# A change to a kernel

A Trainium2 kernel in Tile. Each change is traced through the code before it is run; then its result is given, and at the end why.

## The inputs

From the reference program:

~~~python
kernel_name = 'mk_sandwich_d1_jaxref_r4_343e3b'
_drawn_inputs = setup_inputs
def setup_inputs(seed: int=0):
    np.random.seed(seed)
    _w = jnp.asarray
    def _L0_attn_setup():
        import jax, jax.numpy as jnp
        import numpy as np
        H = 16
        G = 4
        THETA = 10000.0
        def _rope(x, cos, sin):
            x0 = x[..., ::2]
            x1 = x[..., 1::2]
            r0 = x0 * cos - x1 * sin
            r1 = x0 * sin + x1 * cos
            return jnp.stack([r0, r1], axis=-1).reshape(x.shape)
        key = jax.random.key(seed)
        ks = jax.random.split(key, 5)
        B, S, D = (2, 512, 256)
        return {'x': jax.random.normal(ks[0], (B, S, D), jnp.float32), 'Wq': jax.random.normal(ks[1], (D, D), jnp.float32) * 0.02, 'Wk': jax.random.normal(ks[2], (D, D // G), jnp.float32) * 0.02, 'Wv': jax.random.normal(ks[3], (D, D // G), jnp.float32) * 0.02, 'Wo': jax.random.normal(ks[4], (D, D), jnp.float32) * 0.02}
    _L0_attn_in = _L0_attn_setup()
    def _L0_ffn_setup():
        import jax, jax.numpy as jnp
        import numpy as np
        THRESH_FACTOR = 0.7
        def ternary_quantize(w):
            delta = THRESH_FACTOR * jnp.mean(jnp.abs(w))
            return jnp.where(w > delta, 1.0, jnp.where(w < -delta, -1.0, 0.0)).astype(w.dtype)
        key = jax.random.key(seed)
        k1, k2, k3 = jax.random.split(key, 3)
        B, S, D_IN, D_OUT = (8, 1024, 256, 256)
        inp = {'input': jax.random.normal(k1, (B, S, D_IN), dtype=jnp.float32), 'weight': jax.random.normal(k2, (D_OUT, D_IN), dtype=jnp.float32) * (1.0 / np.sqrt(D_IN)), 'alpha': jnp.ones((1,), dtype=jnp.float32), 'bias': jax.random.normal(k3, (D_OUT,), dtype=jnp.float32) * (1.0 / np.sqrt(D_IN))}
        return inp
    _L0_ffn_in = _L0_ffn_setup()
    _d = {'L0_attn_x': _L0_attn_in['x'], 'L0_attn_Wq': _L0_attn_in['Wq'], 'L0_attn_Wk': _L0_attn_in['Wk'], 'L0_attn_Wv': _L0_attn_in['Wv'], 'L0_attn_Wo': _L0_attn_in['Wo'], 'L0_ffn_weight': _L0_ffn_in['weight'], 'L0_ffn_alpha': _L0_ffn_in['alpha'], 'L0_ffn_bias': _L0_ffn_in['bias']}
    _x0 = _d['L0_attn_x']
    _d['L0_attn_x'] = jax.random.normal(jax.random.fold_in(jax.random.key(seed), 1), (8, 1024, 256), dtype=_x0.dtype)
    del _x0
    return _d
def setup_inputs(seed=0):
    import zlib
    import numpy as np
    out = dict(_drawn_inputs(seed))
    spreads = {}
    factors = {'L0_attn_Wq': 3.738, 'L0_attn_Wk': 3.697, 'L0_ffn_bias': 8.0}
    for name, (base, spread) in spreads.items():
        noise = np.random.default_rng([zlib.crc32(name.encode()), seed]).standard_normal(out[name].shape)
        drawn = base * np.exp(spread * noise) if base else spread * noise
        out[name] = jnp.asarray(drawn.astype(out[name].dtype))
    for name, factor in factors.items():
        out[name] = (out[name] * factor).astype(out[name].dtype)
    return out
~~~

## The kernel

This version passes the check below.

~~~python
from contextlib import ExitStack
import concourse.bass as bass
import concourse.tile as tile
from concourse import mybir
from concourse.masks import make_identity
from concourse._compat import with_exitstack
F32 = mybir.dt.float32
F32R = mybir.dt.float32r
AF = mybir.ActivationFunctionType
ALU = mybir.AluOpType
AX = mybir.AxisListType
PSUM = bass.MemoryType.PSUM
DRAM = bass.MemoryType.DRAM
P = 128
H = 16
HKV = 4
G = H // HKV
HD = 16
UT = 4
UQ = UT * P
EPS = 1e-5
THRESH_FACTOR = 0.7
@with_exitstack
def kernel_body(
    ctx: ExitStack,
    tc: tile.TileContext,
    x: bass.AP,
    w_q: bass.AP,
    w_k: bass.AP,
    w_v: bass.AP,
    w_o: bass.AP,
    ffn_w: bass.AP,
    alpha: bass.AP,
    bias: bass.AP,
    cos_q: bass.AP,
    sin_q: bass.AP,
    cos_k: bass.AP,
    sin_k: bass.AP,
    cos_kt: bass.AP,
    sin_kt: bass.AP,
    out: bass.AP,
):
    nc = tc.nc
    B, S, D = x.shape
    DK = HKV * HD
    ROT = D + DK
    QKV = ROT + DK
    ND = D // P
    NK = S // P
    UPB = S // UQ
    NU = B * UPB
    NROW = 3 * HD
    SPU = G * NK
    NSTEP = NU * SPU
    LEAD, START = 11, 10
    const = ctx.enter_context(tc.tile_pool(name="const", bufs=1))
    xp = ctx.enter_context(tc.tile_pool(name="xp", bufs=2))
    small = ctx.enter_context(tc.tile_pool(name="small", bufs=4))
    work = ctx.enter_context(tc.tile_pool(name="work", bufs=2))
    qkp = ctx.enter_context(tc.tile_pool(name="qkp", bufs=1))
    ep = ctx.enter_context(tc.tile_pool(name="ep", bufs=4))
    avp = ctx.enter_context(tc.tile_pool(name="avp", bufs=5))
    tailp = ctx.enter_context(tc.tile_pool(name="tailp", bufs=1))
    dram = ctx.enter_context(tc.tile_pool(name="dram", bufs=3, space=DRAM))
    ps_mx = ctx.enter_context(tc.tile_pool(name="ps_mx", bufs=2, space=PSUM))
    ps_e = ctx.enter_context(tc.tile_pool(name="ps_e", bufs=3, space=PSUM))
    ps_av = ctx.enter_context(tc.tile_pool(name="ps_av", bufs=1, space=PSUM))
    def load_x(u, tag, bufs):
        b, half = divmod(u, UPB)
        t = xp.tile([P, UT, D], F32, tag=tag, name=f"{tag}_{u}", bufs=bufs)
        src = x[b, half * UQ : (half + 1) * UQ, :].rearrange("(t p) d -> p t d", p=P)
        for ts in (slice(0, 2), slice(2, 4)) if u == 0 else (slice(0, 4),):
            nc.sync.dma_start(out=t[:, ts, :], in_=src[:, ts, :])
        return t
    x_sb = {0: load_x(0, "x", 2)}
    ident = const.tile([P, P], F32, name="ident")
    make_identity(nc, ident)
    mhalf = const.tile([P, 2], F32, name="mhalf")
    nc.gpsimd.memset(mhalf, -0.5)
    fill = const.tile([32, 2, P], F32, name="fill")
    for i, value in enumerate((0.0, -1.0)):
        nc.gpsimd.memset(fill[:, i, :], value)
    ident_r = const.tile([P, P], F32R, name="ident_r")
    nc.scalar.copy(ident_r, ident)
    wqkv = tailp.tile([P, ND, QKV], F32, tag="hl0", name="wqkv")
    for src, lo, n in ((w_q, 0, D), (w_k, D, DK), (w_v, ROT, DK)):
        nc.sync.dma_start(
            out=wqkv[:, :, lo : lo + n], in_=src.rearrange("(c p) n -> p c n", p=P)
        )
    cos_q_sb, sin_q_sb = (const.tile([P, S], F32, name=f"{n}_q_sb") for n in ("cos", "sin"))
    cos_k_sb = const.tile([P, NK, DK // 2], F32, name="cos_k_sb")
    sin_k_sb = const.tile([P, NK, DK], F32, name="sin_k_sb")
    nc.sync.dma_start(out=cos_k_sb, in_=cos_k)
    nc.sync.dma_start(out=sin_k_sb, in_=sin_k)
    fill_d = dram.tile([2, 32 * P], F32, tag="fill", name="fill_d", bufs=1)
    for half in range(UPB):
        tok = slice(half * UQ, (half + 1) * UQ)
        nc.sync.dma_start(out=cos_q_sb[:, tok], in_=cos_q[:, tok])
        nc.sync.dma_start(out=sin_q_sb[:, tok], in_=sin_q[:, tok])
        if half == 0:
            nc.sync.dma_start(out=fill_d.rearrange("i (p c) -> p i c", p=32), in_=fill)
            x_sb[1] = load_x(1, "x", 2)
    cos_kt_sb, sin_kt_sb = (const.tile([P, UPB, P], F32, name=f"{n}_kt_sb") for n in ("cos", "sin"))
    nc.sync.dma_start(out=cos_kt_sb, in_=cos_kt)
    nc.sync.dma_start(out=sin_kt_sb, in_=sin_kt)
    bias_bc = const.tile([P, D], F32, name="bias_bc")
    nc.sync.dma_start(out=bias_bc, in_=bias.partition_broadcast(P))
    alpha_bc = const.tile([P, 1], F32, name="alpha_bc")
    nc.sync.dma_start(out=alpha_bc, in_=alpha.partition_broadcast(P))
    k_st, v_aug, q_st = [], [], []
    for i in range(2):
        q_st.append(const.tile([P, G, 2, UQ], F32R, name=f"q_st{i}"))
    for i in range(3):
        k_st.append(const.tile([P, 2, S], F32R, name=f"k_st{i}"))
        v_aug.append(const.tile([P, NK, HKV, 32], F32, name=f"v_aug{i}"))
    def fill_rows(st, value, lo, n):
        width = st.shape[1] * st.shape[2] * (st.shape[3] if len(st.shape) > 3 else 1)
        for a in range(2):
            dst = st[64 * a + lo : 64 * a + lo + n].bitcast(F32)
            nc.sync.dma_start(
                out=dst.rearrange("p j c t -> p (j c t)" if len(st.shape) > 3 else "p c t -> p (c t)"),
                in_=fill_d[value : value + 1, 0:width].to_broadcast([n, width]),
            )
    def fill_constant_parts(i):
        if i > 0:
            fill_rows(k_st[i], 1, NROW, 64 - NROW)
        nc.gpsimd.memset(v_aug[i], 1.0)
    def split_hi(eng, hi, src):
        if eng is nc.gpsimd:
            eng.tensor_scalar(hi, src, 1.0, 0.0, ALU.mult, ALU.add)
        else:
            nc.scalar.copy(hi, src)
    def split_lo(eng, lo, src, hi):
        eng.tensor_tensor(lo, src, hi.bitcast(F32), ALU.subtract)
    def split(eng, hi, lo, src, hi_eng=None):
        split_hi(hi_eng or eng, hi, src)
        split_lo(eng, lo, src, hi)
    def parts_of(w, name):
        return [const.tile(list(w.shape), F32R, name=name + l) for l in "hl"]
    def by_pairs(w):
        return w[:, :, :D].rearrange("p c (m e) -> p c e m", e=2)
    def by_place(w):
        return w[:, :, :D].rearrange("p c (e m) -> p c e m", e=2)
    spare = [1]
    def psum(shape, name, dtype=F32):
        if spare[0]:
            spare[0] += 1
            if spare[0] % 5 < 2:
                return ps_mx.tile(shape, dtype, tag="sm", name=name)
        return ps_e.tile(shape, dtype, tag="se", name=name)
    wt = const.tile([P, ND, D], F32R, name="wt")
    ffn = {}
    def measure():
        ffn["ones"] = work.tile([P, P], F32, tag="qt", name="ones")
        nc.gpsimd.memset(ffn["ones"], 1.0)
        ffn["w"] = tailp.tile([P, ND, D], F32, tag="a0", name="fw")
        nc.sync.dma_start(out=ffn["w"], in_=ffn_w.rearrange("(c p) d -> p c d", p=P))
    def add_up():
        part = ffn["part"] = small.tile([P, 1], F32, tag="part", name="part")
        nc.vector.tensor_reduce(part, ffn["w"], AX.XY, ALU.add, apply_absolute_value=True)
    def threshold():
        tot = psum([P, 1], "tot")
        nc.tensor.matmul(tot, ffn["ones"], ffn["part"], start=True, stop=True)
        delta = ffn["delta"] = small.tile([P, 2], F32, tag="delta", name="delta")
        for i, sign in enumerate((1.0, -1.0)):
            nc.scalar.mul(delta[:, i : i + 1], tot, sign / (D * D))
    def ternarize():
        fw, delta = ffn["w"], ffn["delta"]
        nc.gpsimd.tensor_scalar(delta, delta, THRESH_FACTOR, 0.0, ALU.mult, ALU.add)
        up = ffn["up"] = tailp.tile([P, ND, D], F32, tag="a1", name="up")
        down = tailp.tile([P, ND, D], F32, tag="x10", name="down")
        nc.gpsimd.tensor_scalar(up, fw, delta[:, 0:1], None, ALU.is_gt)
        nc.gpsimd.tensor_scalar(down, fw, delta[:, 1:2], None, ALU.is_lt)
        nc.gpsimd.tensor_tensor(up, up, down, ALU.subtract)
    def transpose_ternary():
        pt = psum([P, ND, D], "pt_w")
        for oc in range(ND):
            for dc in range(ND):
                nc.tensor.transpose(
                    pt[:, dc, oc * P : (oc + 1) * P], ffn["up"][:, oc, dc * P : (dc + 1) * P], ident
                )
        nc.scalar.copy(wt, pt)
    def ln_stats(src):
        n = src.shape[1]
        mv = small.tile([P, 2, 2], F32, tag="mv", name="mv")[:, :n]
        st = small.tile([P, 2, 6], F32, tag="bnst", name="bnst")
        for t in range(n):
            nc.vector.bn_stats(st[:, t, :], src[:, t, :])
        for t in range(n):
            nc.vector.bn_aggr(mv[:, t, :], st[:, t, :])
        sc = small.tile([P, 2, 2], F32, tag="lnsc", name="lnsc")[:, :, :n]
        nc.gpsimd.tensor_scalar(sc[:, 1, :], mv[:, :, 1], EPS, 1.0, ALU.add, ALU.mult)
        nc.gpsimd.tensor_tensor(sc[:, 1, :], sc[:, 1, :], mhalf[:, :n], ALU.pow)
        nc.gpsimd.tensor_scalar(sc[:, 0, :], mv[:, :, 0], -1.0, 0.0, ALU.mult, ALU.add)
        return mv, sc
    def ln_apply(eng, dst, src, stats):
        mv, sc = stats
        for t in range(src.shape[1]):
            if eng is nc.scalar:
                eng.activation(dst[:, t, :], src[:, t, :], AF.Identity, bias=sc[:, 0, t : t + 1])
                eng.mul(dst[:, t, :], dst[:, t, :], sc[:, 1, t : t + 1])
                continue
            eng.tensor_scalar(
                dst[:, t, :],
                src[:, t, :],
                sc[:, 0, t : t + 1] if eng is nc.gpsimd else mv[:, t, 0:1],
                sc[:, 1, t : t + 1],
                ALU.add if eng is nc.gpsimd else ALU.subtract,
                ALU.mult,
            )
    def transposed(src, tag, name, copy=nc.scalar.copy):
        pt = psum([P, ND, 2 * P], f"pt_{name}", F32R)
        for t in range(2):
            for c in range(ND):
                nc.tensor.transpose(
                    pt[:, c, t * P : (t + 1) * P], src[:, t, c * P : (c + 1) * P], ident_r
                )
        dst = work.tile([P, ND, 2 * P], F32R, tag=tag, name=name)
        copy(dst, pt.bitcast(F32))
        return dst
    TERMS = ((0, 0), (0, 1), (1, 0))
    def chunk(part, c):
        return part[c] if isinstance(part, list) else part[:, c]
    def product(out, left, right, terms=TERMS):
        steps = [(i, j, c) for i, j in terms for c in range(ND)]
        for k, (i, j, c) in enumerate(steps):
            nc.tensor.matmul(
                out, chunk(left[i], c), chunk(right[j], c), start=(k == 0), stop=(k == len(steps) - 1)
            )
    def columns(parts, lo, n=P):
        return [part[:, :, lo : lo + n] for part in parts]
    def rotate(eng, x, cos, sin, t2):
        for dst, table in ((t2, sin), (x, cos)):
            eng.tensor_tensor(dst, x, table.unsqueeze(1).to_broadcast(list(x.shape)), ALU.mult)
        eng.tensor_tensor(x[:, 0], x[:, 0], t2[:, 1], ALU.subtract)
        eng.tensor_tensor(x[:, 1], x[:, 1], t2[:, 0], ALU.add)
    dq = {}
    class Project:
        def __init__(self, u, eng):
            self.u, self.eng = u, eng
            self.b, self.half = divmod(u, UPB)
            self.xt, self.sc, self.hl = {}, {}, {}
            self.q_rot = None
            if u not in (1, 2):
                xn = qkp.tile([P, UT, D], F32, tag="xn", name=f"xn_{u}", bufs=2)
                xs = qkp.tile([P, 2, UT, D], F32R, tag="hl", name=f"xs_{u}")
                self.xn = [xn[:, 2 * p : 2 * p + 2, :] for p in range(2)]
                self.xs = [xs[:, :, 2 * p : 2 * p + 2, :] for p in range(2)]
            else:
                self.xn = [
                    tailp.tile([P, 2, D], F32, tag=f"xn{p}", name=f"xn_{u}_{p}") for p in range(2)
                ]
                self.xs = [
                    ep.tile([P, 2, 2, D], F32R, tag="e", name=f"xs_{u}_{p}") for p in range(2)
                ]
        def stats(self, p):
            self.sc[p] = ln_stats(x_sb[self.u][:, 2 * p : 2 * p + 2, :])
        def norm(self, p, eng=None):
            src = x_sb[self.u][:, 2 * p : 2 * p + 2, :]
            ln_apply(eng or self.eng, self.xn[p], src, self.sc[p])
        def hi(self, p, eng=None):
            split_hi(eng or self.eng, self.xs[p][:, 0], self.xn[p])
        def lo(self, p, eng=None):
            split_lo(eng or self.eng, self.xs[p][:, 1], self.xn[p], self.xs[p][:, 0])
        def begin(self, p):
            self.stats(p)
            self.norm(p)
            self.hi(p)
            self.lo(p)
        def x(self, p, l):
            self.xt[p, l] = transposed(self.xs[p][:, l], f"xt{l}", f"xt{l}_{self.u}_{p}")
        def kv(self, p):
            if p == 0:
                self.pkv = psum([P, UQ], f"pkv_{self.u}")
            xt = [self.xt[p, l] for l in range(2)]
            product(self.pkv[:, self.tokens(p)], columns(wqkv_s, D, 2 * DK), xt)
            if p == 1:
                self.kv_t = qkp.tile([P, UQ], F32, tag="kv_t", name=f"kv_t_{self.u}")
                nc.scalar.copy(self.kv_t, self.pkv)
        def v(self):
            lo = 0 if self.u < 2 else DK
            pt = psum([P, UT, P], f"ptv_{self.u}")
            for t in range(UT):
                src = self.kv_t[lo:, t * P : (t + 1) * P]
                nc.tensor.transpose(pt[:, t, lo:], src, ident[lo:, lo:])
            if lo == 0:
                self.k_rot = qkp.tile([P, UT, DK], F32, tag="k_rot", name=f"k_rot_{self.u}")
                nc.scalar.copy(self.k_rot, pt[:, :, :DK])
            if self.u == 0:
                self.split_q(0, (0,))
            nc.scalar.copy(
                v_aug[self.b % 3][:, self.half * UT : (self.half + 1) * UT, :, 0:HD],
                pt[:, :, DK:].rearrange("p t (r d) -> p t r d", d=HD),
            )
        def rotate_k(self, eng=None):
            eng, ts = eng or self.eng, slice(self.half * UT, (self.half + 1) * UT)
            rot = self.k_rot
            t2 = work.tile([P, UT, DK], F32, tag="t2k", name=f"t2k_{self.u}", bufs=1)
            for e in range(2):
                eng.tensor_tensor(
                    t2[:, :, e::2], rot[:, :, 1 - e :: 2], sin_k_sb[:, ts, e::2], ALU.mult
                )
            pairs = rot.rearrange("p t (i e) -> p t i e", e=2)
            cos = cos_k_sb[:, ts].unsqueeze(3).to_broadcast([P, UT, DK // 2, 2])
            eng.tensor_tensor(pairs, pairs, cos, ALU.mult)
            eng.tensor_tensor(rot, rot, t2, ALU.add)
        def split_k(self, eng=None):
            self.k_parts = qkp.tile([P, UT, 2, DK], F32R, tag="k_parts", name=f"ks_{self.u}")
            hi, lo = (self.k_parts[:, :, l] for l in range(2))
            split(eng or self.eng, hi, lo, self.k_rot, nc.scalar)
        def k(self):
            pt = psum([P, UQ], f"ptk_{self.u}", F32R)
            for t in range(UT):
                nc.tensor.transpose(
                    pt[:, t * P : (t + 1) * P],
                    self.k_parts[:, t].rearrange("p l d -> p (l d)"),
                    ident_r,
                )
            self.hl["k"] = qkp.tile([P, UQ], F32R, tag="hlk", name=f"hlk_{self.u}", bufs=2)
            nc.scalar.copy(self.hl["k"], pt.bitcast(F32))
        def kv_and_dram(self):
            u = self.u
            for p in range(2):
                self.kv(p)
            d_k = dram.tile([DK, UQ], F32, tag="d_k", name=f"d_k_{u}")
            nc.sync.dma_start(out=d_k, in_=self.kv_t[:DK])
            self.k_rot = qkp.tile([P, 2, P], F32, tag="k_rot", name=f"k_rot_{u}")
            src = d_k.rearrange("(m e) (g t) -> e g m t", e=2, t=P)
            for e in range(2):
                nc.sync.dma_start(out=self.k_rot[:, e, :], in_=src[e])
        def kt(self):
            rotate(
                self.eng, self.k_rot, cos_kt_sb[:, self.half], sin_kt_sb[:, self.half],
                work.tile([P, 2, P], F32, tag="t2k", name=f"t2k_{self.u}", bufs=1),
            )
            hl = qkp.tile([P, 2, 2, P], F32R, tag="k_parts", name=f"ks_{self.u}")
            split(self.eng, hl[:, 0], hl[:, 1], self.k_rot)
            dk = self.dk = dram.tile([2, DK, UQ], F32, tag="dk", name=f"dk_{self.u}")
            dst = dk.rearrange("l (m e) (g t) -> l e g m t", e=2, t=P)
            for l in range(2):
                for e in range(2):
                    nc.sync.dma_start(out=dst[l, e], in_=hl[:, l, e, :].bitcast(F32))
            self.stack_keys()
        def q_product(self, p):
            if self.q_rot is None:
                self.q_rot = qkp.tile([P, 2, UQ], F32, tag="xn", name=f"q_rot_{self.u}", bufs=2)
            pq = psum([P, 2, 2 * P], f"pq_{self.u}_{p}")
            for e in range(2):
                product(pq[:, e], columns(wqkv_s, e * P), [self.xt[p, l] for l in range(2)])
            nc.scalar.copy(self.q_rot[:, :, self.tokens(p)], pq)
        def tokens(self, p):
            return slice(2 * p * P, 2 * (p + 1) * P)
        def rotate_q(self, p, eng=None):
            eng = eng or self.eng
            ts = slice(self.half * UQ + 2 * p * P, self.half * UQ + 2 * (p + 1) * P)
            rot = self.q_rot[:, :, self.tokens(p)]
            t2 = work.tile([P, 2, 2 * P], F32, tag="t2", name=f"t2_{self.u}_{p}")
            rotate(eng, rot, cos_q_sb[:, ts], sin_q_sb[:, ts], t2)
        def split_q(self, p, parts=(0, 1), eng=None, hi_eng=None):
            if "q" not in self.hl:
                self.hl["q"] = qkp.tile([P, 2, 2, UQ], F32R, tag="hl", name=f"hlq_{self.u}")
            eng, src = eng or self.eng, self.q_rot[:, :, self.tokens(p)]
            hi, lo = (self.hl["q"][:, l, :, self.tokens(p)] for l in range(2))
            if 0 in parts:
                split_hi(hi_eng or eng, hi, src)
            if 1 in parts:
                split_lo(eng, lo, src, hi)
        def q(self, p):
            self.q_product(p)
            self.rotate_q(p)
            self.split_q(p)
        def q_to_dram(self):
            dq[self.u] = dram.tile([2, D, UQ], F32, tag="dq", name=f"dq_{self.u}")
            rows = dq[self.u].rearrange("l (b c i e) t -> l c b i (e t)", c=2, e=2, i=HD // 2)
            for l in range(2):
                for c in range(2):
                    src = self.hl["q"][64 * c : 64 * (c + 1), l].rearrange("p e t -> p (e t)")
                    nc.sync.dma_start(out=rows[l, c], in_=src.bitcast(F32))
        def stack_keys(self):
            keys = slice(self.half * UQ, (self.half + 1) * UQ)
            src = self.dk.rearrange("l (r a d) t -> a l d r t", a=2, d=HD)
            for a in range(2):
                for band, l in enumerate((0, 0, 1)):
                    row = 64 * a + HD * band
                    nc.sync.dma_start(
                        out=k_st[self.b % 3][row : row + HD, :, keys].bitcast(F32), in_=src[a, l]
                    )
    def row_pickers():
        sel = q_st[1].rearrange("p j c t -> p (j c t)")[:, : 4 * G * P]
        nc.vector.memset(sel.bitcast(F32), 0.0)
        sel = sel.rearrange("p (l e j x) -> p l e j x", l=2, e=2, j=G)
        selk = tailp.tile([P, 2, P], F32R, tag="hl1", name="selk")
        nc.vector.memset(selk.bitcast(F32), 0.0)
        half = small.tile([P, P // 2], F32, tag="half", name="half", bufs=1)
        nc.vector.tensor_tensor(half, ident[:, : P // 2], ident[:, P // 2 :], ALU.add)
        eye = half.rearrange("p (a j d) -> p j a d", a=2, j=G)
        for e in range(2):
            for band, l in enumerate((0, 1, 0)):
                rows = sel[:, l, e].rearrange("p j (a b d e) -> p j a b d e", a=2, e=2, d=HD // 2)
                nc.vector.tensor_copy(rows[:, :, :, band, :, e], eye)
        eye = ident.rearrange("p (l r a d) -> p l r a d", l=2, r=2, a=2)
        for band, l in enumerate((0, 0, 1)):
            rows = selk.rearrange("p r (a b d) -> p r a b d", a=2, d=HD)
            nc.vector.tensor_copy(rows[:, :, :, band, :], eye[:, l])
        shift = const.tile([P, 1], F32, name="shift")
        rows = ident.rearrange("p (a d) -> p a d", a=2)[:, :, NROW:]
        nc.vector.tensor_reduce(shift, rows, AX.XY, ALU.add)
        nc.vector.tensor_scalar(shift, shift, -1.0, None, ALU.mult)
        return sel, selk, shift
    class PickRows:
        def __init__(self, sels):
            self.sel, self.selk, self.shift = sels
        def k(self, u, r):
            ps = psum([P, UQ], f"pk_{u}_{r}")
            nc.tensor.matmul(ps, self.selk[:, r], projects[u].hl["k"], start=True, stop=True)
            nc.scalar.activation(
                k_st[0][:, r, u * UQ : (u + 1) * UQ], ps, AF.Identity, bias=self.shift
            )
        def q(self, j, c, p=None):
            tok = slice(0, UQ) if p is None else slice(2 * p * P, 2 * (p + 1) * P)
            ps = psum([P, UQ], f"pqs_{j}_{c}")[:, tok]
            rows = slice(64 * c, 64 * (c + 1))
            for k, (l, e) in enumerate(((0, 0), (0, 1), (1, 0), (1, 1))):
                nc.tensor.matmul(
                    ps,
                    self.sel[rows, l, e, j, :],
                    projects[0].hl["q"][rows, l, e, tok],
                    start=(k == 0),
                    stop=(k == 3),
                )
            copy = nc.vector.tensor_copy if j == p == 0 else nc.scalar.copy
            copy(q_st[0][:, j, c, tok], ps)
    def stack_queries(u):
        for a in range(2):
            for band, l in enumerate((0, 1, 0)):
                row = 64 * a + HD * band
                nc.sync.dma_start(
                    out=q_st[u % 2][row : row + HD].bitcast(F32),
                    in_=dq[u][l].rearrange("(a j c d) t -> a d j c t", c=ND, a=2, j=G)[a],
                )
        fill_rows(q_st[u % 2], 0, NROW, 64 - NROW if u == 1 else 2)
    mx = {}
    def block_queries(i, r2=slice(None)):
        u, j = divmod(i, G)
        if u < NU - 1:
            return q_st[u % 2][:, j, r2, :]
        return q_st[u % 2][:, :, r2, j * P : (j + 1) * P]
    def max_half(k, r2):
        i, m = divmod(k, NK)
        u = i // G
        ch, t = divmod(m, UT)
        queries = block_queries(i, r2)
        queries = queries[:, t * P : (t + 1) * P] if u < NU - 1 else queries[:, t]
        ks = k_st[(u // UPB) % 3]
        if m == 0 and r2 == 0:
            mx[i] = small.tile([P, 2, UT, 2, 2], F32, tag="mx", name=f"mx_{i}")
        sc = ps_mx.tile([P, 2, 512], F32, tag="sm", name=f"sm_{i}_{m}_{r2}")
        for a in range(2):
            rows = slice(64 * a, 64 * a + 64)
            nc.tensor.matmul(
                sc[:, a, :],
                queries[rows],
                ks[rows, r2, ch * 512 : (ch + 1) * 512],
                start=True,
                stop=True,
            )
            yield
        nc.vector.tensor_reduce(mx[i][:, ch, t, :, r2], sc, AX.X, ALU.max)
    mhl = {}
    def shift_split(i):
        m = mx.pop(i)
        mc = small.tile([P, UT, 2, 2], F32, tag="mc", name=f"mc_{i}")
        nc.vector.tensor_tensor(mc, m[:, 0], m[:, 1], ALU.max)
        hl = mhl[i] = small.tile([P, 2, 2, 2 * UT], F32R, tag="mhl", name=f"mhl_{i}")
        order = "(r t)" if i // G < NU - 1 else "(t r)"
        hi, lo = (hl[:, :, l].rearrange(f"p a {order} -> p t a r", r=2) for l in range(2))
        nc.vector.tensor_copy(hi, mc)
        nc.vector.tensor_tensor(lo, mc, hi.bitcast(F32), ALU.subtract)
    def shift_rows(i):
        hl = mhl.pop(i)
        pm = psum([8 * UT, P], f"pm_{i}", F32R)
        nc.tensor.transpose(pm, hl.rearrange("p a l x -> p (a l x)"), ident_r)
        mh = work.tile([8 * UT, P], F32, tag="mh", name=f"mh_{i}")
        nc.scalar.copy(mh, pm.bitcast(F32))
        n = 4 * UT
        for a in range(2):
            row = 64 * a + NROW
            dst = block_queries(i)[row : row + 2].bitcast(F32)
            if len(dst.shape) == 4:
                dst = dst.rearrange("l j c t -> l (j c) t")
            nc.sync.dma_start(out=dst, in_=mh[n * a : n * a + n, :])
    es, av_ps, av_sb, d_av = {}, {}, {}, {}
    def exp_half(n, r2):
        i, kt = divmod(n, NK)
        ks = k_st[(i // G // UPB) % 3]
        queries = block_queries(i, r2)
        e = es[n, r2] = ep.tile([P, 2, 512], F32, tag="e", name=f"e_{i}_{kt}_{r2}")
        late = n + LEAD >= NSTEP
        if late:
            sc2 = ps_mx.tile([P, 2, 512], F32, tag="sm", name=f"se_{i}_{kt}_{r2}")
        for a in range(2):
            rows = slice(64 * a, 64 * a + 64)
            if late:
                sc = sc2[:, a, :]
            else:
                sc = ps_e.tile([P, 512], F32, tag="se", name=f"se_{i}_{kt}_{r2}_{a}")
            nc.tensor.matmul(
                sc if len(queries.shape) == 2 else sc.rearrange("p (j t) -> p j t", j=G),
                ks[rows, r2, kt * P : (kt + 1) * P],
                queries[rows],
                start=True,
                stop=True,
            )
            if not late:
                nc.scalar.activation(e[:, a, :], sc, AF.Exp, scale=1.0 / D**0.5)
            yield
        if late:
            nc.scalar.activation(e, sc2, AF.Exp, scale=1.0 / D**0.5)
    def av_step(n):
        i, kt = divmod(n, NK)
        u, j = divmod(i, G)
        va = v_aug[(u // UPB) % 3]
        if kt == 0:
            av_ps[0] = ps_av.tile([P, UQ], F32, tag="av", name=f"av_{i}")
        e = [es.pop((n, r2)) for r2 in range(2)]
        for r in (1, 2, 3, 0):
            nc.tensor.matmul(
                av_ps[0][32 * r : 32 * r + 32, :],
                va[:, kt, r, :],
                e[r // 2][:, r % 2, :],
                start=(kt == 0),
                stop=(kt == NK - 1),
            )
    def av_out(i):
        u, j = divmod(i, G)
        a = av_sb[u, j] = avp.tile([P, UQ], F32, tag="avsb", name=f"avsb_{i}")
        if i < NU * G - 1:
            nc.scalar.copy(a, av_ps[0])
        else:
            half = UQ // 2
            nc.scalar.copy(a[:, :half], av_ps[0][:, :half])
            nc.vector.tensor_copy(a[:, half:], av_ps[0][:, half:])
        if u < NU - 1:
            if j == 0:
                d_av[u] = dram.tile([H, 32, UQ], F32, tag="d_av", name=f"d_av_{u}")
            nc.sync.dma_start(out=d_av[u][HKV * j : HKV * (j + 1)], in_=a)
    class Tail:
        width = 2
        def __init__(self, u):
            self.u = u
            self.xr = load_x(u, "xr", 1)
            self.a, self.on, self.hl, self.xt, self.x1, self.sc = {}, {}, {}, {}, {}, {}
        def new(self, what, p):
            shape, dtype = ([P, 2, 2, D], F32R) if what == "hl" else ([P, 2, D], F32)
            return tailp.tile(shape, dtype, tag=f"{what}{p}", name=f"{what}_{self.u}_{p}")
        def eng(self, p):
            return nc.gpsimd
        def copy(self, p):
            return nc.scalar.copy
        def tiles(self, p):
            return slice(self.width * p, self.width * (p + 1))
        def fetch(self):
            for c in range(2):
                self.on[c] = self.new("xn", c)
                nc.sync.dma_start(
                    out=self.on[c].rearrange("p t d -> p (t d)"),
                    in_=d_av[self.u][8 * c : 8 * c + 8, 0:HD, :],
                )
            self.den = small.tile([P, UQ // 8], F32, tag="den", name=f"den_{self.u}", bufs=1)
            nc.sync.dma_start(
                out=self.den, in_=d_av[self.u][:, HD, :].rearrange("i (g t) -> i g t", g=8)
            )
        def invert(self):
            nc.vector.reciprocal(self.den, self.den)
            d_rec = dram.tile([2, 2 * HKV, UQ], F32, tag="d_rec", name=f"d_rec_{self.u}")
            nc.sync.dma_start(
                out=d_rec.rearrange("c i (g t) -> (c i g) t", g=8), in_=self.den
            )
            for c in range(2):
                self.a[c] = self.new("a", c)
                nc.sync.dma_start(
                    out=self.a[c].rearrange("p t d -> p (t d)"),
                    in_=d_rec[c].unsqueeze(1).to_broadcast([2 * HKV, HD, UQ]),
                )
        def o(self, c):
            nc.gpsimd.tensor_tensor(self.on[c], self.on[c], self.a[c], ALU.mult)
            self.split(c)
        def heads(self, t):
            tok = slice(t * P, (t + 1) * P)
            return [
                [self.hl[c][:, l].rearrange("p t d -> p (t d)")[:, tok] for c in range(2)]
                for l in range(2)
            ]
        def split(self, p):
            hl = self.hl[p] = self.new("hl", p)
            if self.eng(p) is nc.gpsimd:
                split_hi(nc.gpsimd, hl[:, 0], self.on[p])
            else:
                self.copy(p)(hl[:, 0], self.on[p])
            split_lo(self.eng(p), hl[:, 1], self.on[p], hl[:, 0])
        def x(self, p, l):
            self.xt[p, l] = transposed(self.hl[p][:, l], f"ot{l}", f"ot{l}_{self.u}_{p}")
        def attn(self, p):
            pa = psum([P, self.width, D], f"pa_{self.u}_{p}")
            for t in range(self.width):
                product(pa[:, t, :], self.heads(self.width * p + t), wo_s)
            self.a[p] = self.new("a", p)
            self.copy(p)(self.a[p], pa)
        def add(self, p):
            x1 = self.x1[p] = self.new("x1", p)
            ln_apply(self.eng(p), x1, self.a[p], self.sc[p])
            self.eng(p).tensor_tensor(x1, x1, self.xr[:, self.tiles(p), :], ALU.add)
        def norm(self, p):
            self.on[p] = self.new("xn", p)
            ln_apply(self.eng(p), self.on[p], self.x1[p], self.sc[p])
        def stats_a(self, p):
            self.sc[p] = ln_stats(self.a[p])
            self.add(p)
        def stats_x(self, p):
            self.sc[p] = ln_stats(self.x1[p])
            self.norm(p)
            self.split(p)
        def stats_f(self, p):
            self.sc[p] = ln_stats(self.a[p])
            self.end(p)
        def ffn(self, p):
            eng = self.eng(p)
            pf = psum([P, self.width, D], f"pf_{self.u}_{p}")
            for t in range(self.width):
                xt = columns([self.xt[p, l] for l in range(2)], t * P)
                product(pf[:, t, :], xt, [wt], ((0, 0), (1, 0)))
            f = self.a[p] = self.new("a", p)
            bias = bias_bc.unsqueeze(1).to_broadcast([P, self.width, D])
            if eng is nc.gpsimd:
                nc.scalar.activation(f, pf, AF.Identity, scale=alpha_bc)
                eng.tensor_tensor(f, f, bias, ALU.add)
            else:
                eng.scalar_tensor_tensor(f, pf, alpha_bc, bias, ALU.mult, ALU.add)
        def end(self, p):
            u, f = self.u, self.a[p]
            ln_apply(self.eng(p), f, f, self.sc[p])
            self.eng(p).tensor_tensor(f, self.x1[p], f, ALU.add)
            b, half = divmod(u, UPB)
            tiles = out[b, half * UQ : (half + 1) * UQ, :].rearrange("(t p) d -> p t d", p=P)
            nc.sync.dma_start(out=tiles[:, self.tiles(p), :], in_=f)
    class LastTail(Tail):
        width = 1
        def __init__(self, u):
            super().__init__(u)
            self.xn = qkp.tile([P, UT, D], F32, tag="xn", name="xn_last", bufs=2)
        def new(self, what, p):
            i = (B - 3) % 3 if what == "x1" else (B - 2) % 3
            if what == "xn":
                return self.xn[:, p : p + 1]
            if what == "hl":
                tile = k_st[i][:, p // 2, (p % 2) * 2 * D : (p % 2 + 1) * 2 * D]
                return tile.rearrange("p (l t d) -> p l t d", l=2, t=1)
            return v_aug[i][:, 2 * p : 2 * p + 2].rearrange("p t r d -> p (t r d)").unsqueeze(1)
        def eng(self, p):
            return nc.vector if p else nc.gpsimd
        def copy(self, p):
            return nc.vector.tensor_copy if p == 1 else nc.scalar.copy
        def heads(self, t):
            return [self.xt[t, l] for l in range(2)]
        def n(self, t):
            pt = psum([P, G, HKV, 32], f"po_{self.u}_{t}")
            for j in range(G):
                nc.tensor.transpose(
                    pt[:, j].rearrange("p r d -> p (r d)"),
                    av_sb[self.u, t][:, j * P : (j + 1) * P],
                    ident,
                )
            if self.eng(t) is nc.gpsimd:
                po = work.tile([P, G, HKV, 32], F32, tag="qt", name=f"pos_{self.u}_{t}")
                nc.scalar.copy(po, pt)
                pt = po
            rec = small.tile([P, G, HKV], F32, tag="rec", name=f"rec_{self.u}_{t}")
            nc.vector.reciprocal(rec, pt[:, :, :, HD])
            self.on[t] = self.new("xn", t)
            nc.vector.tensor_tensor(
                self.on[t][:, 0, :].rearrange("p (j r d) -> p j r d", r=HKV, d=HD),
                pt[:, :, :, 0:HD],
                rec.unsqueeze(3).to_broadcast([P, G, HKV, HD]),
                ALU.mult,
            )
            self.split(t)
        def o(self, p):
            xt = transposed(self.hl[p][:, :, 0, :], "ot0", f"ot_{self.u}_{p}", self.copy(p))
            for l in range(2):
                self.xt[p, l] = xt[:, :, l * P : (l + 1) * P]
        x = o
        def sa(self, p):
            self.sc[p] = ln_stats(self.a[p])
        sf = sa
        def sx(self, p):
            self.sc[p] = ln_stats(self.x1[p])
        def warm(self, n):
            for _ in range(n):
                nc.tensor.matmul(self.junk, ident_r, k_st[1][:, 0, :UQ], start=True, stop=True)
    todo = {}
    def at(step, f, *args):
        assert step >= -START
        todo.setdefault(step, []).append((f, args))
    projects, tails = {}, {}
    def begin_project(u):
        projects[u] = Project(u, nc.gpsimd)
    def begin_tail(u):
        tails[u] = Tail(u) if u < NU - 1 else LastTail(u)
    def part(of, u, name, *args):
        getattr(of[u], name)(*args)
    wo_s = []
    def prepare_wo():
        wo = tailp.tile([P, ND, D], F32, tag="hl1", name="wo")
        rows = w_o.rearrange("(r c h d) n -> h r d c n", r=HKV, c=2, h=2)
        for i in range(2 * HKV):
            nc.sync.dma_start(out=wo[HD * i : HD * (i + 1)], in_=rows[i // HKV, i % HKV])
        wo_s.extend(parts_of(wo, "wo"))
        split(nc.gpsimd, *wo_s, wo)
    def load(u):
        x_sb[u] = load_x(u, "x", 2)
    P_PARTS = (
        (26, "begin", 0), (33, "x", 0, 0), (34, "x", 0, 1), (42, "begin", 1), (44, "x", 1, 0),
        (47, "x", 1, 1), (49, "kv_and_dram"), (51, "q", 0), (52, "kt"), (53, "v"), (55, "q", 1),
        (57, "q_to_dram"),
    )
    L_PARTS = (
        (12, "n", 0), (13, "o", 0), (15, "attn", 0), (16, "stats_a", 0), (19, "stats_x", 0),
        (21, "n", 1), (22, "x", 0), (23, "o", 1), (23, "ffn", 0), (24, "attn", 1),
        (25, "stats_a", 1), (25, "stats_f", 0), (26, "n", 2), (27, "stats_x", 1), (28, "o", 2),
        (29, "attn", 2), (29, "x", 1), (30, "stats_a", 2), (30, "ffn", 1), (31, "stats_f", 1),
    )
    FIRST = (45, 49, 50, 51, 55, 56, 57, 61, 60, 59, 63, 64)
    T_PARTS = (
        (1, "fetch"), (6, "invert"), (7, "o", 0), (8, "o", 1), (10, "attn", 0), (13, "attn", 1),
        (13, "stats_a", 0), (17, "stats_a", 1), (19, "stats_x", 0), (23, "stats_x", 1),
        (24, "x", 0, 0), (25, "x", 0, 1), (26, "ffn", 0), (27, "x", 1, 0), (29, "x", 1, 1),
        (31, "ffn", 1), (31, "stats_f", 0), (33, "stats_f", 1),
    )
    warm = []
    def keep_warm(n):
        for _ in range(n):
            nc.tensor.matmul(warm[0], ident_r, sels[0][:, 0, 0], start=True, stop=True)
    x_parts = [("x", p, l) for p in range(2) for l in range(2)]
    pick = lambda name, *args: getattr(picks[0], name)(*args)
    def first(name, *args):
        return lambda: getattr(projects[0], name)(*args)
    def second(name, *args):
        return lambda: getattr(projects[1], name)(*args)
    def third(name, *args):
        return lambda: getattr(projects[2], name)(*args)
    for k, fs in enumerate((
        [second("x", 1, 0), second("x", 1, 1), second("kv", 0)],
        [second("kv", 1), (pick, "q", 0, 0, 1), (pick, "q", 0, 1, 1), second("v"),
         second("rotate_k", nc.vector), second("split_k", nc.vector)],
        [second("k"), (pick, "q", 1, 0), (pick, "k", 1, 0), (pick, "k", 1, 1)],
        [(pick, "q", 1, 1), second("q_product", 0)],
        [second("q_product", 1), third("stats", 0), third("norm", 0, nc.scalar), (keep_warm, 2)],
        [third("stats", 1), third("hi", 0, nc.scalar), third("lo", 0), (pick, "q", 2, 0),
         (keep_warm, 3)],
        [(pick, "q", 2, 1), third("norm", 1, nc.scalar), third("hi", 1, nc.scalar),
         third("lo", 1), (keep_warm, 3), (fill_constant_parts, 1)],
        [third("x", 0, 0), third("x", 0, 1), (pick, "q", 3, 0), (keep_warm, 2)],
        [third("x", 1, 0), third("x", 1, 1), second("rotate_q", 0), (keep_warm, 2)],
        [third("kv_and_dram"), second("split_q", 0)],
        [third("v"), second("rotate_q", 1), (pick, "q", 3, 1)],
        [second("split_q", 1), second("q_to_dram")],
        [third("kt")],
        [],
        [(fill_constant_parts, 2)],
        [],
        [third("q", 0)],
        [],
        [third("q", 1), (stack_queries, 1)],
        [third("q_to_dram")],
    )):
        for f in fs:
            at(k - START, *(f if isinstance(f, tuple) else (f,)))
    for u in range(3, NU):
        start = SPU * (u - 4)
        steps = FIRST if u == 3 else [k for k, *_ in P_PARTS]
        at(start + steps[0] - 6, load, u)
        if u == 3:
            for k, stage in (
                (7, measure), (9, prepare_wo), (11, add_up), (13, threshold), (15, ternarize),
                (22, transpose_ternary),
            ):
                at(k, stage)
        at(start + steps[0] - 1, begin_project, u)
        for k, (_, *p) in zip(steps, P_PARTS):
            at(start + k, part, projects, u, *p)
    for u in range(2, NU):
        at(SPU * (u - 1) + 1, stack_queries, u)
    for u in range(NU - 1):
        start = SPU * (u + 1)
        at(start + 1, begin_tail, u)
        for k, *p in T_PARTS:
            at(start + (k - 3 if u == NU - 2 and k > 1 else k), part, tails, u, *p)
    at(SPU * (NU - 1) + 8, begin_tail, NU - 1)
    for k, *p in L_PARTS:
        at(SPU * (NU - 1) + k, part, tails, NU - 1, *p)
    def halves_by(n):
        return 2 * (n + 1 + START) + (0 if n < 2 else 1 if n < 5 else 2 * (LEAD - START))
    def banked(n):
        names = ("x", "q", "v", "kv_and_dram", "attn", "ffn", "n", "o")
        return any(f is part and args[2] in names[: 6 + 2 * (n > SPU * (NU - 1))] for f, args in todo.get(n, ()))
    def step(n):
        first, end = halves_by(n - 1), halves_by(n)
        ahead = [divmod(h, 2) for h in range(first, min(end, 2 * NSTEP))]
        for r2 in range(max(2, len(ahead))):
            halves = []
            if 0 <= n < NSTEP and r2 < 2:
                halves.append(exp_half(n, r2))
            if r2 < len(ahead):
                halves.append(max_half(*ahead[r2]))
            for a in range(2):
                for half in halves:
                    next(half)
                if r2 == 0 and n > NK and n % NK == 1 and a == (1 if banked(n) else 0):
                    av_out(n // NK - 1)
            for half in halves:
                next(half, None)
            if r2 == (1 if ahead else 0):
                if due and due[0][0] <= end // 2 - 1:
                    shift_rows(due.pop(0)[1])
                for f, args in todo.pop(n, ()):
                    f(*args)
        if n > 0:
            av_step(n - 1)
        for k, r2 in ahead:
            i, m = divmod(k, NK)
            if r2 == 1 and m == NK - 1:
                shift_split(i)
                due.append((k + (1 if i < 2 else 2), i))
    E = mybir.EngineType
    due, picks = [], []
    with tc.manual_schedule(engines={E.PE, E.DVE, E.Activation, E.Pool}):
        sels = row_pickers()
        warm.append(ps_av.tile([P, UQ], F32, tag="av", name="warm"))
        keep_warm(11)
        p0 = projects[0] = Project(0, nc.vector)
        p1 = projects[1] = Project(1, nc.gpsimd)
        for p in range(2):
            p0.stats(p)
        wqkv_s = parts_of(wqkv, "wqkv")
        nc.scalar.copy(by_place(wqkv_s[0]), by_pairs(wqkv))
        nc.scalar.copy(wqkv_s[0][:, :, D:], wqkv[:, :, D:])
        for p in range(2):
            p0.norm(p)
            p0.hi(p)
        for p in range(2):
            p0.lo(p)
        split_lo(nc.gpsimd, wqkv_s[1][:, :, D:], wqkv[:, :, D:], wqkv_s[0][:, :, D:])
        split_lo(nc.gpsimd, by_place(wqkv_s[1]), by_pairs(wqkv), by_place(wqkv_s[0]))
        fill_constant_parts(0)
        for p in range(2):
            p1.stats(p)
        load(2)
        p2 = projects[2] = Project(2, nc.gpsimd)
        for p in x_parts:
            part(projects, 0, *p)
        p0.q_product(0)
        p0.kv(0)
        p0.kv(1)
        p0.rotate_q(0)
        p0.v()
        p1.norm(0)
        p1.hi(0)
        p1.lo(0)
        p1.norm(1)
        p0.q_product(1)
        p0.rotate_k()
        p0.split_k()
        p0.split_q(0, (1,))
        p1.hi(1, nc.scalar)
        p0.rotate_q(1, nc.gpsimd)
        p0.k()
        spare[0] = 0
        picks.append(PickRows(sels))
        picks[0].q(0, 0, 0)
        p1.lo(1, nc.vector)
        picks[0].k(0, 0)
        picks[0].q(0, 1, 0)
        picks[0].k(0, 1)
        p1.x(0, 0)
        p1.x(0, 1)
        p0.split_q(1, eng=nc.gpsimd, hi_eng=nc.scalar)
        for n in range(-START, 2):
            step(n)
    with tc.manual_schedule(engines={E.PE, E.DVE, E.Activation}):
        for n in range(2, NSTEP + 1):
            step(n)
        av_out(NU * G - 1)
        assert not todo and not due
    spare[0] = 1
    with tc.manual_schedule(engines={E.PE, E.DVE, E.Activation, E.Pool}):
        last = tails[NU - 1]
        last.junk = ps_av.tile([P, UQ], F32, tag="av", name="junk")
        for name, p in (
            ("stats_x", 2), ("n", 3), ("warm", 5), ("o", 3), ("warm", 4), ("attn", 3), ("x", 2),
            ("warm", 4), ("sa", 3), ("ffn", 2), ("warm", 8), ("add", 3), ("sx", 3), ("sf", 2),
            ("norm", 3), ("split", 3), ("warm", 8), ("x", 3), ("end", 2), ("warm", 4), ("ffn", 3),
            ("stats_f", 3),
        ):
            getattr(last, name)(p)
def _tables(S, D, DK):
    import numpy as np
    inv = np.float32(1.0) / np.float32(10000.0) ** (
        np.arange(0, D, 2, dtype=np.float32) / np.float32(D)
    )
    ang = np.arange(S, dtype=np.float32)[:, None] * inv[None, :]
    c, s = np.cos(ang), np.sin(ang)
    ck, sk = (np.concatenate([t[:, : HD // 2]] * (DK // HD), axis=1) for t in (c, s))
    of_kt = [
        t.reshape(-1, UT, P, DK // 2).transpose(1, 3, 0, 2).reshape(P, -1, P) for t in (ck, sk)
    ]
    sk = np.stack([-sk, sk], axis=-1).reshape(S, DK)
    of_k = [t.reshape(S // P, P, -1).transpose(1, 0, 2) for t in (ck, sk)]
    return [np.ascontiguousarray(t).astype(np.float32) for t in (c.T, s.T, *of_k, *of_kt)]
_TABLES = ["cos_q", "sin_q", "cos_k", "sin_k", "cos_kt", "sin_kt"]
_INS = [
    "L0_attn_x",
    "L0_attn_Wq",
    "L0_attn_Wk",
    "L0_attn_Wv",
    "L0_attn_Wo",
    "L0_ffn_weight",
    "L0_ffn_alpha",
    "L0_ffn_bias",
]
def kernel(**inputs):
    import numpy as np
    import concourse.bacc as bacc
    from concourse.bass_utils import run_bass_kernel_spmd
    nc = bacc.Bacc("TRN2", target_bir_lowering=False, num_devices=1)
    given = {name: np.ascontiguousarray(inputs[name]) for name in _INS}
    shape = given["L0_attn_x"].shape
    tables = _tables(shape[1], shape[2], given["L0_attn_Wk"].shape[1])
    for name, table in zip(_TABLES, tables):
        given[f"rope_{name}"] = table
    arrays, args = {}, []
    for name, a in given.items():
        arrays[f"in_{name}"] = a
        args.append(
            nc.dram_tensor(
                f"in_{name}", a.shape, mybir.dt.from_np(a.dtype), kind="ExternalInput"
            ).ap()
        )
    args.append(nc.dram_tensor("out_x", shape, F32, kind="ExternalOutput").ap())
    with tile.TileContext(nc, schedule_with_timeline_sim=True) as tc:
        kernel_body(tc, *args)
    r = run_bass_kernel_spmd(nc, [arrays], core_ids=[0])
    return r.results[0]["out_x"]
~~~

## The check

Each version is built for the chip and then run in the instruction-level simulator with its race detector on. The run must end, and the outputs must be finite and agree with the reference within bounds. A version can fail by a data race, a semaphore race, a deadlock, NaN or inf, wrong values, a read of memory that it has not written, or a refusal by the build. The simulator fills memory that was never written with NaN and refuses most reads of bytes that still belong to an earlier tile. Tile gives a tile its slot at its first write; tiles of one tag take their slots in the order in which the code first writes them, while other ready work may be reordered; a deadlock over slots is found when the kernel is built. The race detector takes semaphore waits and drains, with what follows from them, as order. Queue order serves between TensorE's matmuls and transposes, except in the row-tile case below; on another engine it does not order a compute instruction's write after an earlier compute instruction's read, whatever the distance. It also counts as data races, when nothing orders them, two engines on one PSUM bank and 32-partition quadrant, reads included; two matmuls from different row tiles of one tiling mode into one bank and quadrant; and two Pool instructions in which different Q7 cores both read or both write the same 16 partitions, the cores being counted from each operand's start partition. A wait on an engine's compute instruction covers its earlier compute instructions. Most reads of SBUF or PSUM bytes last written under another tensor's name are refused, padding included.

## Change 1, to the kernel above

~~~diff
--- before.py
+++ after.py
@@ -719,8 +719,8 @@
     def load(u):
         x_sb[u] = load_x(u, "x", 2)
     P_PARTS = (
-        (26, "begin", 0), (33, "x", 0, 0), (34, "x", 0, 1), (42, "begin", 1), (44, "x", 1, 0),
-        (47, "x", 1, 1), (49, "kv_and_dram"), (51, "q", 0), (52, "kt"), (53, "v"), (55, "q", 1),
+        (26, "begin", 0), (35, "x", 0, 0), (36, "x", 0, 1), (41, "begin", 1), (45, "x", 1, 0),
+        (48, "x", 1, 1), (49, "kv_and_dram"), (51, "v"), (52, "kt"), (53, "q", 0), (55, "q", 1),
         (57, "q_to_dram"),
     )
     L_PARTS = (
@@ -729,12 +729,12 @@
         (25, "stats_a", 1), (25, "stats_f", 0), (26, "n", 2), (27, "stats_x", 1), (28, "o", 2),
         (29, "attn", 2), (29, "x", 1), (30, "stats_a", 2), (30, "ffn", 1), (31, "stats_f", 1),
     )
-    FIRST = (45, 49, 50, 51, 55, 56, 57, 61, 60, 59, 63, 64)
+    FIRST = (45, 49, 50, 51, 55, 56, 57, 59, 60, 61, 63, 64)
     T_PARTS = (
-        (1, "fetch"), (6, "invert"), (7, "o", 0), (8, "o", 1), (10, "attn", 0), (13, "attn", 1),
-        (13, "stats_a", 0), (17, "stats_a", 1), (19, "stats_x", 0), (23, "stats_x", 1),
-        (24, "x", 0, 0), (25, "x", 0, 1), (26, "ffn", 0), (27, "x", 1, 0), (29, "x", 1, 1),
-        (31, "ffn", 1), (31, "stats_f", 0), (33, "stats_f", 1),
+        (1, "fetch"), (7, "invert"), (8, "o", 0), (9, "o", 1), (15, "attn", 0), (18, "attn", 1),
+        (18, "stats_a", 0), (21, "stats_a", 1), (23, "stats_x", 0), (27, "x", 0, 0),
+        (28, "x", 0, 1), (29, "ffn", 0), (29, "stats_x", 1), (32, "x", 1, 0), (33, "x", 1, 1),
+        (34, "ffn", 1), (34, "stats_f", 0), (37, "stats_f", 1),
     )
     warm = []
     def keep_warm(n):
@@ -794,7 +794,9 @@
         start = SPU * (u + 1)
         at(start + 1, begin_tail, u)
         for k, *p in T_PARTS:
-            at(start + (k - 3 if u == NU - 2 and k > 1 else k), part, tails, u, *p)
+            if u == NU - 2 and k > 1:
+                k -= 3 if k < 10 else 6
+            at(start + k, part, tails, u, *p)
     at(SPU * (NU - 1) + 8, begin_tail, NU - 1)
     for k, *p in L_PARTS:
         at(SPU * (NU - 1) + k, part, tails, NU - 1, *p)
~~~

### Trace

**Step 1. The diff, hunk by hunk.** Constants: NU = 16, NK = 8, SPU = 32, NSTEP = 512.
- `P_PARTS`: `x` 0 moves from 33/34 to 35/36, `begin` 1 from 42 to 41, and `x` 1 from 44/47 to 45/48. `v` moves from 53 to 51 and `q` 0 from 51 to 53. Touched, among others: tags xn, hl, xt0/xt1, kv_t and PSUM `se`.
- `FIRST`: 61, 60, 59 becomes 59, 60, 61, for unit 3 only.
- `T_PARTS`: most parts move later, the last to 37. Touched, among others: tags a0/a1, xn0/xn1, hl0/hl1, x10/x11, xr, ot0/ot1.
- Shift for u = 14: 3 for 1 < k < 10, 6 for k ≥ 10.

**Step 2. Does FIRST still pair with the right parts?** Entries 7 to 9 of `P_PARTS` were q0, kt, v with 61, 60, 59; they are now v, kt, q0 with 59, 60, 61. Each part of unit 3 keeps its step: v at 27, kt at 28, q0 at 29. Nothing alters there.

**Step 3. `v` before `q`.** `v` reads `self.kv_t[lo:, ...]`, which `kv(1)` writes within `kv_and_dram` at 49. For u ≥ 3, `lo` is 64 and `k_rot` is not touched, so `kt` still sees the tile that the DMAs of 49 filled. `v` writes `v_aug[b % 3]` at 32u-77. The batch that held this buffer ends with unit u-5 or earlier, whose last AV is near 32(u-4) = 32u-128. The buffer is out of use by then.

**Step 4. `q` after `x`.** xt0 and xt1 have 2 slots each. Unit u writes them at 35/36 and 45/48 and reads them at 49, 53 and 55; unit u+1 writes at 67. Both pieces survive until their last read.

**Step 5. Tag hl (one slot).** In steady state: xs_u from 26 to 48, hlq_u from 53 to 57, xs_{u+1} from 58. Around unit 3 it is tighter: xs_4 is first written at 26, hlq_3 at 29, and xs_4 is last read at 48. So hlq_3 waits for the PE transposes of 48. Is that a cycle? The writers of hlq_3 are Pool instructions, and Pool is not in the manual set for steps 2 to 512. The readers are DMAs into dq_3, needed by `stack_queries(3)` at 65. No PE, DVE or ACT instruction up to 48 needs hlq_3, and Pool's `begin(1)` of unit 4 can go ahead. No cycle.
Tag xn (2 slots): xn_4 takes one at 26 and q_rot_3 the one xn_3 left. q_rot_4 at 53 takes xn_4's, free after `lo` at 41.

**Step 6. Inputs.** x_4 is loaded at 20 and last read at 41; x_5 is loaded at 52 into the other of two slots. `begin_project` at 25 precedes `begin` at 26.

**Step 7. Tail order, middle trip.** With start s: x 0 at 27/28 after `stats_x` 0 at 23; ffn 0 at 29; `stats_x` 1 at 29; x 1 at 32/33; ffn 1 at 34; `stats_f` at 34 and 37. Each producer precedes its reader: attn 15 and 18 before `stats_a` 18 and 21. Within step 18, attn 1 stands before `stats_a` 0, which reads a0 only.

**Step 8. Overlap of tail u with u+1.** Tail u+1 begins at s+33.
- xr (1 slot): xr_u is last read by `add` at 21.
- xn0/xn1: `fetch` at 33; last reads at 23 and 29.
- hl0/hl1: new at 40/41; last reads at 28 and 33. At step 33 the list holds tail u's x before the new fetch, since `at` appends in u order.
- a0/a1: `invert` at 39; last uses at 34 and 37.
- x10/x11: new at 50/53; last reads at 34 and 37.

**Step 9. Tail 13 against tail 14.** Tail 13 (s = 448): x 1 at 480/481, ffn 1 and `stats_f` 0 at 482, `stats_f` 1 at 485. Tail 14 (s = 480): fetch 481, invert 484, o 485/486, attn 489/492, `stats_a` 492/495, `stats_x` 497/503, x 501/502, ffn 503, x 506/507, ffn 508, `stats_f` 508/511. Here `self.a[c] = self.new("a", c)` at 484 writes a_14_1, while `end(1)` of tail 13 uses a_13_1 at 485. Tag a1 has one slot. Does this deadlock?

**Step 10. Following that edge.** The first write of a_14_1 is a DMA on nc.sync, which is in no manual set. It waits for the release of a_13_1. That needs the DVE `bn_stats` of 485, some Pool work and the output DMA. The DVE's manual order before it holds `reciprocal(self.den)` of 484, which needs only den_14 from 481. The first reader of a_14_1 is `o(1)` at 486, on Pool; the first PE reader of what follows is attn at 489. So nothing that releases a_13_1 needs a_14_1. The output DMA stands later in the code on the same issuer, but it is ready work that can be scheduled ahead of a DMA without a slot. The tiles are separate and the slot wait covers every accessor, the output DMA included, so no race arises. It only costs time.

**Step 11. Tail 14 against LastTail.** xr_15 is first written at 488, while xr_14 is read by `add` at 492 and 495. The first reader of xr_15 is `stats_a` 0 at 496, on Pool; the DVE reads it from 505. Every release precedes the first need, again with an unordered DMA as writer.

**Step 12. ot0, 2 slots, near the end.** Writes in the step loop: 493 (L), 501 (T), 502 (L), 503 (L), 506 (T), 508 (L), 509 (L). The crowded point is 503: T's ffn 0 reads the tile of 501 and stands first in the list; L's `o` 1 takes that slot, then L's ffn 0 reads the tile of 502. At 508, T's ffn 1 reads the tile of 506 and L's `o` 2 uses the other slot. At 509, `x` 1 takes the slot freed at 508. Never a third live tile.

**Step 13. PSUM, AV and leftovers.** Each moved part's `psum` tile is consumed by an ACT instruction in the same part, so the PE and ACT orders agree. `banked(n)` moves `av_out` between a = 0 and 1, both before `av_step(n-1)` re-allocates the bank. In `v` for u ≥ 3, all transposes come from row 64, one row tile. The last part is at 511 and the loop reaches 512, so `assert not todo and not due` holds. Shapes, terms and arithmetic are unaltered, and no buffer grows.

**Step 14. Weighing.** No missing write, no cycle and no change of values was found. The riskiest new access is a_14_1's DMA at 484 ahead of tail 13's `end(1)` at 485. It closes because its first reader is `o` 1 at 486 and its queue is not manually ordered. If anything fails, a slot deadlock there is the likeliest. The forecast is a pass.

Verdict before the run: it passes the check (chance of passing: 85 in 100).

### Result

The version passed the check.

## Why change 1 passed

A near version deadlocked:

~~~text
DeadlockException: Deadlock detected!
Tile xr_1_3211 (needed by I-3212, InstDMACopy from kernel.py::73) is waiting for a slot of tag 'xr' of pool 'xp' (bufs=1); all of that tag's slots are held by xr_0_1998.
Tile x_6_3566 (needed by I-3567, InstDMACopy from kernel.py::73) is waiting for a slot of tag 'x' of pool 'xp' (bufs=2); all of that tag's slots are held by x_4_1170, x_5_2314.
Tile xt0_4_0_1634 (needed by I-1635, InstTensorCopy from kernel.py::219) is waiting for a slot of tag 'xt0' of pool 'work' (bufs=2); all of that tag's slots are held by xt0_3_0_1377, xt0_3_1_1594.
[cut]
~~~

From that version to this one:

~~~diff
--- before.py
+++ after.py
@@ -720,5 +720,5 @@
         x_sb[u] = load_x(u, "x", 2)
     P_PARTS = (
-        (17, "begin", 0), (24, "x", 0, 0), (25, "x", 0, 1), (41, "begin", 1), (45, "x", 1, 0),
+        (26, "begin", 0), (35, "x", 0, 0), (36, "x", 0, 1), (41, "begin", 1), (45, "x", 1, 0),
         (48, "x", 1, 1), (49, "kv_and_dram"), (51, "v"), (52, "kt"), (53, "q", 0), (55, "q", 1),
         (57, "q_to_dram"),
~~~

The tightest place for this line is the start-up, where unit 3 follows `FIRST` and unit 4 follows `P_PARTS`. Tag `xt0` in `work` has 2 slots. Unit 3 (start -32) fills them at steps 17 and 23. It reads them in `kv_and_dram` at 25, `q` 0 at 29 and `q` 1 at 31. Unit 4 (start 0) now asks for a slot at 35, because of `(35, "x", 0, 0)`. Both tiles have been read by then.

The near version had `(24, "x", 0, 0)`. Its `xt0_4_0` came at 24, before any of those reads. The copy in `transposed` is `nc.scalar.copy`, and PE and Activation are both in `tc.manual_schedule`. The copy therefore stood ahead of the instructions that would free its slot. Those are PE matmuls, and PE cannot run on to them: the four score tiles of step 25 come first, `ps_e` has three slots, and the `AF.Exp` reads that free them stand behind the copy on Activation. The message names this: `xt0_4_0` waits, with the slots held by `xt0_3_0` and `xt0_3_1`. The waits of `xr_1` and `x_6` are likely consequences, as engines stopped behind that copy.

In steady state even 24 clears, since the previous unit's `q` 1 falls at 55 - 32 = 23. Only the pair 3 and 4 breaks.

The deciding rule comes from the code (`bufs=2`, manual order) and the message: in a fixed engine order, a tile's first write must come after the last reads of the tile whose slot it takes, when the engine that does those reads in turn waits for the engine of that write.

On a chip. No chip run of this version is shown, and a pass in the simulator leaves that open.

The trace in hindsight. The forecast was right. Step 4 is the step that should have decided it, but it tests steady state alone. "Unit u writes them at 35/36 and 45/48 and reads them at 49, 53 and 55" is not true of unit 3, which writes at 17/18 and 23/24 and reads at 25, 29 and 31. The handover to unit 4 at 35 was never compared, though step 5 does so for `hl`.
Step 7, "which reads a0 only": `stats_a` calls `add`, which also reads `self.xr`. This is harmless.
The pass settles the build-order doubts of steps 5, 10 and 11: no slot cycle arose through `hl`, `a1` or `xr`. Step 10 leans on an assumption about how the builder reorders a DMA that lacks a slot.

To carry over. When a step table for a software pipeline is moved, compare each tag's new first-write step with the previous unit's last reads, and do so also for the start-up unit that runs on its own table. In manually ordered engine streams, a copy placed before the reads that free its slot deadlocks when the engine that does those reads in turn waits for the copy's engine.
